# A change to a kernel

A Trainium2 kernel in raw Bass. Each change is traced through the code before it is run; then its result is given, and at the end why.

## The inputs

From the reference program:

~~~python
kernel_name = 'mk_pixart_resid_d1_seqx_r4_e6dc56'
~~~

The reference program's inputs, by name, type and shape:

~~~text
x: float32 [4, 512, 256]
cond_1024: float32 [4, 256]
ctx_1024: float32 [4, 512, 256]
mask_BxS_bf0: bool [4, 512]
mask_BxS2_bf0: bool [4, 512]
L0_xcond_n1_w: float32 [6, 512, 256]
L0_xcond_n1_b: float32 [6, 512]
L0_xcond_n2_w: float32 [6, 512, 256]
L0_xcond_n2_b: float32 [6, 512]
L0_xcond_n3_w: float32 [6, 512, 256]
L0_xcond_n3_b: float32 [6, 512]
L0_xcond_qkv_w: float32 [6, 768, 256]
L0_xcond_so_w: float32 [6, 256, 256]
L0_xcond_cq_w: float32 [6, 256, 256]
L0_xcond_ck_w: float32 [6, 256, 256]
L0_xcond_cv_w: float32 [6, 256, 256]
L0_xcond_co_w: float32 [6, 256, 256]
L0_xcond_f1_w: float32 [6, 1024, 256]
L0_xcond_f1_b: float32 [6, 1024]
L0_xcond_f2_w: float32 [6, 256, 1024]
L0_xcond_f2_b: float32 [6, 256]
L0_ffn_router_w: float32 [256, 8]
L0_ffn_router_b: float32 [8]
L0_ffn_w1: float32 [8, 256, 512]
L0_ffn_b1: float32 [8, 512]
L0_ffn_w2: float32 [8, 512, 256]
L0_ffn_b2: float32 [8, 256]
~~~

## The kernel

This version passes the check below. Parts that the changes do not touch are left out, as marked.

~~~python
from contextlib import ExitStack
import numpy as np
import concourse.bass as bass
from concourse import mybir
F32, BF16, U8, U32 = mybir.dt.float32, mybir.dt.bfloat16, mybir.dt.uint8, mybir.dt.uint32
ALU, ACT, AX = mybir.AluOpType, mybir.ActivationFunctionType, mybir.AxisListType.X
NL, D, H, DFF, HD = 6, 256, 16, 1024, 16
B, S = 4, 512
T = B * S
NE, FE, CAP = 8, 512, 640
P = 128
KD = D // P
TT = S // P
# ... lines 14 to 48 stand in the diff
    def __init__(self):
        self.layer = 0
    def at(self, count, per_layer):
        return count + self.layer * per_layer
    def jobs(self, k, per_job):
# ... lines 54 to 59 stand in the diff
    slot(1, p2=True, p1=True, tail=False, head=True)
    with eng.Fori(0, NL - 1) as layer:
        place.layer = layer
        for k in range(2, 2 + NJ):
            slot(k, p2=True, p1=True, tail=True, head=True)
    place.layer = NL - 2
    for k in range(2 + NJ, 2 * NJ):
        slot(k, p2=True, p1=True, tail=True, head=k + 1 < 2 * NJ)
# ... lines 68 to 71 left out
        sb = lambda name, shape, dt=F32: top.enter_context(nc.sbuf_tensor(name, shape, dt))
# ... lines 73 to 77 left out
        maskrow = sb("maskrow", [2 * B, S], BF16)
# ... lines 79 to 81 left out
def prepare(nc, a, x, mod, ident, identb, eps, maskrow):
    with ExitStack() as ctx:
        sb = lambda name, shape, dt=F32: ctx.enter_context(nc.sbuf_tensor(name, shape, dt))
        sem = lambda name: ctx.enter_context(nc.semaphore(name))
        NN = 3 * NL
# ... lines 87 to 98 left out
        ps = ctx.enter_context(nc.psum_tensor("pps", [P, 8, 512], F32))
# ... lines 100 to 208 left out
def layers(nc, a, x, mod, ident, identb, eps, maskrow):
    with ExitStack() as ctx:
        sb = lambda name, shape, dt=F32: ctx.enter_context(nc.sbuf_tensor(name, shape, dt))
        sem = lambda name: ctx.enter_context(nc.semaphore(name))
        wself = sb("wself", [P, 4, KD, D])
        wcross = sb("wcross", [P, 4, KD, D])
        wf1 = sb("wf1", [P, KD, DFF])
# ... lines 216 to 241 stand in the diff
        mv = sb("mv", [P, TT, 2])
        lnv = sb("lnv", [P, TT])
# ... lines 244 to 262 stand in the diff
        s_p1full = sem("scores_ready")
        s_p1free = sem("scores_reduced")
        s_p2full = sem("shifted_ready")
        s_prob = sem("probs_ready")
# ... lines 267 to 273 stand in the diff
        s_xnat = sem("normed_ready")
        s_rot = sem("rope_done")
        s_hi = sem("high_part_ready")
        s_r1 = sem("high_residual_ready")
        s_mid = sem("mid_part_ready")
        s_low = sem("low_part_ready")
        s_mpart = sem("shift_parts_ready")
# ... lines 281 to 314 stand in the diff
            start[k] = len(number)
            for at, names in sorted(slot_chunks(k).items()):
                for name in names:
                    number[(k, *name)] = len(number)
        assert start[2 + NJ] - start[2] == CHUNKS_PER_LAYER
# ... lines 320 to 336 stand in the diff
            return place.at(norm_index(k, what) + add, NJ + B)
        def norm_row(k, what):
            if what == "LT":
# ... lines 340 to 344 left out
        def _(sp):
# ... lines 346 to 353 left out
            def load_cross_ffn(k):
                for i in range(4):
                    sp.dma_start(wcross[:, i, :, :], at_layer("wcross", k)[:, i].rearrange("l (k p) o -> p (l k) o", p=P)).then_inc(s_wcross, 16)
                sp.dma_start(wf1[:, :, :], at_layer("f1T", k).rearrange("l (k p) o -> p (l k) o", p=P)).then_inc(s_wffn, 16)
                sp.dma_start(wf2[:, :, :], at_layer("f2T", k).rearrange("l (k p) o -> p (l k) o", p=P)).then_inc(s_wffn, 16)
                sp.dma_start(f1b[:, :], at_layer("f1b", k).rearrange("l p f -> p (l f)")).then_inc(s_wffn, 16)
# ... lines 360 to 398 stand in the diff
                    sp.wait_ge(s_full, side_done)
                    load_cross_ffn(k)
                if head and is_cross(k + 1):
                    wait_filled(sp, place, k, "HV", 1)
                    b = (k + 1) % B
                    sp.dma_start(ctxT[:, :, :], a["ctxT"].rearrange("(k p) n -> p k n", p=P)[:, :, b * S:(b + 1) * S]).then_inc(s_ctx, 16)
                if k % NJ == 6 and k < NJ:
                    sp.wait_ge(s_full, side_done)
                    load_self(k + NJ)
# ... lines 408 to 430 stand in the diff
                if j or w:
                    pool.wait_ge(s_mid, done)
                    pool.wait_ge(s_low, done)
# ... lines 434 to 448 stand in the diff
                    split(k, k + 1, 1)
                if tail and is_cross(k - 2):
                    j = k - 2
                    tiles = slice(TT * (j % B), TT * (j % B + 1))
                    pool.wait_ge(s_xnat, norms(place, k, "LT", 1))
                    pool.wait_ge(s_wffn, place.at(64 * (j // NJ + 1), 64))
                    nc.gpsimd.tensor_tensor(x[:, tiles, :], x[:, tiles, :], f2b[:, None, :].to_broadcast([P, TT, D]),
                                            ALU.add).then_inc(s_bias, 1)
            run_slots(pool, place, head0, slot)
        @blk.tensor
        def _(pe):
# ... lines 460 to 468 stand in the diff
                tr.then_inc(s_full, 1)
            def project_T(bank, w, act_T, m):
                for k in range(KD):
                    mm = nc.tensor.matmul(bank, w[:, k, m * P:(m + 1) * P], act_T[:, k, :], start=(k == 0), stop=(k == KD - 1))
                mm.then_inc(s_full, 1)
            def project(bank, w, act_T, t0, nk):
                for i in range(2):
                    t = t0 + i
                    for k in range(nk):
                        mm = nc.tensor.matmul(bank[:, i * D:(i + 1) * D], act_T[:, k, t * P:(t + 1) * P], w[:, k, :],
                                              start=(k == 0), stop=(k == nk - 1))
                mm.then_inc(s_full, 1)
            def side_work(k, what, c):
# ... lines 482 to 500 left out
                elif what in ("HQ", "HK", "HV"):
# ... lines 502 to 509 left out
                    src = ctxT if is_cross(j) and i > 0 else xnT
# ... lines 511 to 513 left out
                    else:
                        project(begin(k, what, c), w, src, 2 * c, KD)
                elif what == "M":
                    j = k - 1 if c == 1 else k
# ... lines 518 to 524 stand in the diff
                    th, cc = divmod(c, 4)
                    if c == 0:
                        wait_read(pe, place, k, "LT", 0)
                        wait_read(pe, place, k, "LT", 1)
                        pe.wait_ge(s_wffn, place.at(64 * ((k - 2) // NJ + 1), 64))
                    bank = begin(k, what, c)
                    for i in range(2):
                        f = 2 * cc + i
                        for kk in range(KD):
                            mm = nc.tensor.matmul(bank[:, i * D:(i + 1) * D], wf1[:, kk, f * P:(f + 1) * P],
                                                  nT[:, kk, th * (S // 2):(th + 1) * (S // 2)],
# ... lines 536 to 554 stand in the diff
                if kt == 0 and (j > 0 or u > 0):
# ... lines 556 to 594 stand in the diff
            place = Place()
            act.preload_act_table_set(EXP_SET)
            def exp(j, u, i):
                n = 4 * u + i
# ... lines 599 to 605 stand in the diff
                    wait_filled(act, place, k, "T1", 3)
                act.wait_ge(s_pv, place.jobs(j, 16) + 4 * g + 4)
                nc.scalar.activation(osum[:, g, :], psv[:, 0, :], ACT.Copy).then_inc(s_os, 1)
            def rstd_guess(k, what):
                act.wait_ge(s_var, norms(place, k, what, 1))
                nc.scalar.activation(lnv[:, :], mv[:, :, 1], ACT.Ln, bias=eps[:, 0:1]).then_inc(s_ln, 1)
                act.wait_ge(s_ln, norms(place, k, what, 1))
# ... lines 613 to 619 stand in the diff
                    g = mod[:, row + 3 * layer, c, b:b + 1]
                    be = mod[:, row + 3 * layer, KD + c, b:b + 1]
                else:
# ... lines 623 to 669 stand in the diff
                    modulate(-1, "HT", c)
                hi(0, 0)
                mid(0, 0)
                hi(0, 1)
# ... lines 674 to 705 stand in the diff
            place = Place()
            steps = [0]
            def step(ins):
                steps[0] += 1
                ins.then_inc(s_dve, 1)
                return steps[0]
            def wait_step(n):
                dve.wait_ge(s_dve, place.at(n, DVE_PER_LAYER))
            def stats(k, what, t):
                j = k - 2 if what == "LT" else k + 1
                if t == 0:
                    if what == "LT":
                        wait_read(dve, place, k, "O", 1)
                    elif steps[0]:
                        wait_step(steps[0])
                step(nc.vector.bn_stats(st[:, t, :], x[:, TT * (j % B) + t, :]))
            def aggregate(what):
                wait_step(steps[0])
                nc.vector.memset(fence_at[:, :], 0.0)
                for t in range(TT):
                    n = step(nc.vector.bn_aggr(mv[:, t, :], st[:, t, :]))
                wait_step(n)
                nc.vector.tensor_scalar(ve[:, :], mv[:, :, 1], EPS, None, ALU.add).then_inc(s_var, 1)
            def normalise(k, what):
                j = k - 2 if what == "LT" else k + 1
                dve.wait_ge(s_guess, norms(place, k, what, 1))
                wait_step(step(nc.vector.scalar_tensor_tensor(lnv[:, :], y0[:, :], -0.5, y0[:, :], ALU.mult, ALU.mult)))
                wait_step(step(nc.vector.tensor_tensor(lnv[:, :], lnv[:, :], ve[:, :], ALU.mult)))
                wait_step(step(nc.vector.scalar_tensor_tensor(y0[:, :], lnv[:, :], 1.5, y0[:, :], ALU.add, ALU.mult)))
            def normed(k, what, t):
                j = k - 2 if what == "LT" else k + 1
                ins = nc.vector.tensor_scalar(xnat[:, t, :], x[:, TT * (j % B) + t, :], mv[:, t, 0:1], y0[:, t:t + 1],
# ... lines 738 to 763 stand in the diff
                        if j == 0 and w == 0:
                            dve.wait_ge(s_table, 32)
                        else:
# ... lines 767 to 780 stand in the diff
                aggregate("HT")
                normalise(-1, "HT")
                for t in range(TT):
# ... lines 784 to 790 stand in the diff
                    steps_at_loop[0] = steps[0]
# ... lines 792 to 823 stand in the diff
            run_slots(dve, place, head0, slot)
def experts(nc, a, x, ident, eps, out):
    with ExitStack() as ctx:
        sb = lambda name, shape, dt=F32: ctx.enter_context(nc.sbuf_tensor(name, shape, dt))
        sem = lambda name: ctx.enter_context(nc.semaphore(name))
# ... lines 829 to 859 left out
        ps = ctx.enter_context(nc.psum_tensor("eps8", [P, 8, 512], F32))
# ... lines 861 to 1104 left out
def rope_tables():
    half = HD // 2
    inv = np.float32(1.0) / np.power(np.float32(10000.0), (np.arange(half, dtype=np.float32) / np.float32(half))).astype(np.float32)
    ang = (np.arange(S, dtype=np.float32)[:, None] * inv.astype(np.float32)).astype(np.float32)
    rows = np.repeat(ang.T, H, axis=0).astype(np.float64)
    return np.cos(rows).astype(np.float32), np.sin(rows).astype(np.float32)
def kernel(**inputs):
# ... lines 1112 to 1114 left out
    w = lambda n: g["L0_xcond_" + n]
    c = np.ascontiguousarray
# ... lines 1117 to 1122 stand in the diff
        "condT": c(g["cond_1024"].T),
        "ctxT": c(g["ctx_1024"].reshape(T, D).T),
        "mask": c(g["mask_BxS_bf0"].view(np.uint32)),
# ... lines 1126 to 1133 stand in the diff
        "f2b": c(w("f2_b")),
        "cos": cos,
# ... lines 1136 to 1150 left out
~~~

## The check

Each version is built for the chip and then run in the instruction-level simulator with its race detector on. The run must end, and the outputs must be finite and agree with the reference within bounds. A version can fail by a data race, a semaphore race, a deadlock, NaN or inf, wrong values, a read of memory that it has not written, or a refusal by the build. The simulator fills memory that was never written with NaN and refuses most reads of bytes that still belong to an earlier tile. The race detector takes semaphore waits and drains, with what follows from them, as order. Queue order serves between TensorE's matmuls and transposes, except in the row-tile case below; on another engine it does not order a compute instruction's write after an earlier compute instruction's read, whatever the distance. It also counts as data races, when nothing orders them, two engines on one PSUM bank and 32-partition quadrant, reads included; two matmuls from different row tiles of one tiling mode into one bank and quadrant; and two Pool instructions in which different Q7 cores both read or both write the same 16 partitions, the cores being counted from each operand's start partition. A wait on an engine's compute instruction covers its earlier compute instructions. Most reads of SBUF or PSUM bytes last written under another tensor's name are refused, padding included.

## Change 1, to the kernel above

~~~diff
--- before.py
+++ after.py
@@ -14,35 +14,37 @@
 NT = T // P
 NJ = 2 * B
 EPS = 1e-5
-RING1 = 3
 RING2 = 2
-CHUNK_STEPS = (0, 2)
-CHUNK_PLACES = {
-    "HV": [1, 3], "T1": [4, 5, 6, 7], "HT": [5, 6], "HQ": [7, 8], "HK": [10, 11],
-    "T2": [11, 12], "O": [13, 14], "LT": [19, 20],
+PAIRS = 32
+SHORT_PLACES = {
+    "HV": [1, 3], "T1": [2, 6, 9, 11], "HT": [5, 7], "HQ": [8, 10], "HK": [12, 14],
+    "T2": [16, 17], "O": [18, 20],
 }
-SHIFT_PLACES = (20, 4)
-FFN1_PLACES = (22, 28)
-FFN2_PLACES = (25, 31)
-NORM_STEPS = {
-    "HT": dict(stats=[0, 1, 2, 3], aggregate=4, newton=6, tiles=[6, 7, 8, 8]),
-    "LT": dict(stats=[30, 31, 32, 33], aggregate=34, newton=35, tiles=[35, 35, 35, 35]),
+LONG_PLACES = {
+    "T1": [1, 3, 5, 7], "HV": [2, 4], "HT": [6, 8], "T2": [9, 10], "HQ": [11, 14], "O": [12, 13],
+    "HK": [15, 16], "LT": [18, 19], "F1": [20, 21, 22, 23, 24, 25, 26, 27], "F2": [28, 29, 30, 31],
 }
-GUESS_PLACES = {"HT": 2, "LT": 18}
-SPLIT_PLACES = (10, 12, 16, 18)
-PV_STEP = 1
-LAST_COPY_STEP = 2
+SHIFT_PLACES = (19, 4)
+NORM_PLACES = {
+    "HT": dict(stats=[0, 0, 1, 1], aggregate=1, newton=3, tiles=[3, 3, 4, 4]),
+    "LT": dict(stats=[13, 13, 13, 13], aggregate=14, newton=16, tiles=[16, 16, 17, 17]),
+}
+GUESS_PLACES = {"HT": 2, "LT": 15}
+SHORT_SPLIT = (13, 15, 18, 20)
+LONG_SPLIT = (17, 19, 22, 23)
+GELU_PLACES = (24, 28)
 SLOT_UNITS = 16
 MASKED = -3.0e38
-Q_PARTS = (0, 0, 0, 1, 1, 2)
-K_PARTS = (0, 1, 2, 0, 1, 0)
+Q_PARTS = (0, 0, 1, 0, 1, 2)
+K_PARTS = (0, 1, 0, 2, 1, 0)
 NPROD = len(Q_PARTS)
-MASK_ROW = NPROD * HD
-SHIFT_ROW = MASK_ROW + 1
-ROWS = SHIFT_ROW + 2
+HALF = 64
+BLOCK = NPROD // 2 * HD
+FIRST_ROWS = BLOCK + 1
+ROWS = HALF + BLOCK + 2
 VROW = H * (HD + 1) + HD
 FT = DFF // P
-CHUNKS_PER_LAYER = 192
+CHUNKS_PER_LAYER = 200
 DVE_PER_LAYER = 196
 EXP_SET = "natural_log_exp_and_others"
 class Place:
@@ -54,6 +56,12 @@
         return self.at(k * per_job, NJ * per_job)
 def is_cross(k):
     return k % NJ >= B
+def head_of(g, i):
+    return H // 2 * (i // 2) + 2 * g + i % 2
+def first_rows(e):
+    return HALF * e
+def second_rows(e):
+    return HALF * (1 - e)
 def run_slots(eng, place, head0, slot):
     head0()
     slot(0, p2=False, p1=True, tail=False, head=True)
@@ -216,26 +224,27 @@
         wf2 = sb("wf2", [P, FT, D])
         f1b = sb("f1b", [P, FT])
         f2b = sb("f2b", [P, D])
-        qs = [sb(f"qstack{i}", [ROWS, H, S], BF16) for i in range(2)]
-        ks = [sb(f"kstack{i}", [ROWS, H, S], BF16) for i in range(2)]
-        parts = sb("parts", [P, 3, KD, S], BF16)
+        qs = [sb(f"qstack{i}", [P, H, S], BF16) for i in range(2)]
+        ks = [sb(f"kstack{i}", [P, H, S], BF16) for i in range(2)]
+        parts = [sb(f"parts{w}", [P, 2, KD, S], BF16) for w in range(2)]
+        low = sb("low", [P, KD, S], BF16)
         ropep = sb("ropep", [P, 4, S])
         rot = sb("rot", [P, KD, S])
         prob = sb("prob", [P, 8, S])
-        v = [sb(f"v{b}", [P, TT, VROW]) for b in range(B)]
+        v = [sb(f"v{b}", [P, TT, VROW]) for b in range(2)]
         xnT = sb("xnT", [P, KD, S])
-        xnat = sb("xnat", [P, TT, D])
         ctxT = sb("ctxT", [P, KD, S])
         osum = sb("osum", [P, 4, S])
         anat = sb("anat", [P, TT, D])
-        hT = sb("hT", [P, FT, S // 2])
-        aT = hT[:, 0:4, :].rearrange("p (k a) n -> p k (a n)", k=KD)
+        hT = [sb(f"hT{th}", [P, FT, S // 2]) for th in range(2)]
+        xnat = hT[1][:, 4:8, :]
+        aT = hT[0][:, 0:4, :].rearrange("p (k a) n -> p k (a n)", k=KD)
         nT = anat[:, :, :].rearrange("p (k a) n -> p k (a n)", k=KD)
         cos = sb("cos", [P, S])
         sin = sb("sin", [P, S])
         negmax = sb("negmax", [P, 2, TT, H // 2])
         mres = sb("mres", [P, 2, TT, H // 2])
-        mpart = sb("mpart", [P, 2, TT, 2, H // 2], BF16)
+        mpart = sb("mpart", [P, 2, TT, 2, 2, H // 4], BF16)
         mrow = sb("mrow", [16, 2, S], BF16)
         recip = sb("recip", [P, TT, H])
         st = sb("st", [P, TT, 6])
@@ -244,19 +253,20 @@
         y0 = sb("y0", [P, TT])
         ve = sb("ve", [P, TT])
         fence_at = sb("fence_at", [P, 1])
-        bounce = [nc.dram_tensor(f"bounce{i}", (3, D, S), BF16, kind="Internal").ap() for i in range(2)]
+        bounce = [nc.dram_tensor(f"bounce{i}", (NPROD, D, S), BF16, kind="Internal").ap() for i in range(2)]
         psum = lambda name, n: ctx.enter_context(nc.psum_tensor(name, [P, n, 512], F32))
-        ps1 = psum("ps1", RING1)
+        ps1 = psum("ps1", 4)
         ps2 = psum("ps2", RING2)
         psv = psum("psv", 1)
-        side = psum("side", 2)
+        side = psum("side", 1)
         s_wself = sem("wself_loaded")
         s_wcross = sem("wcross_loaded")
         s_wffn = sem("wffn_loaded")
         s_table = sem("tables_loaded")
         s_ctx = sem("context_loaded")
         s_bounce = [sem(f"bounce_written{i}") for i in range(2)]
-        s_stack = [sem(f"stack_loaded{i}") for i in range(2)]
+        s_first = [sem(f"first_rows_loaded{i}") for i in range(2)]
+        s_second = [sem(f"second_rows_loaded{i}") for i in range(2)]
         s_mload = [sem(f"shift_loaded{i}") for i in range(2)]
         s_init = sem("stack_ones_set")
         s_vones = sem("v_ones_set")
@@ -267,7 +277,8 @@
         s_pv = sem("pv_unit_done")
         s_os = sem("pv_group_copied")
         s_full = sem("chunk_filled")
-        s_read = [sem(f"chunk_read{i}") for i in range(2)]
+        s_read = sem("chunk_read")
+        s_gelu = sem("gelu_done")
         s_var = sem("variance_ready")
         s_ln = sem("log_ready")
         s_guess = sem("rstd_guess_ready")
@@ -281,34 +292,35 @@
         s_bias = sem("ffn_bias_added")
         s_dve = sem("dve_step")
         blk = ctx.enter_context(nc.Block())
-        STACK_DMAS = 16 * (2 * NPROD + 1)
+        FIRST_DMAS = 16 * 6
+        SECOND_DMAS = 16 * 4
+        PART_DMAS = 16 * NPROD
+        def is_ffn(k):
+            return k >= 2 and is_cross(k - 2)
         def slot_chunks(k):
             p2, p1 = 1 <= k <= 2 * NJ, k < 2 * NJ
             tail, head = k >= 2, k + 1 < 2 * NJ
-            ffn = tail and is_cross(k - 2)
+            places = LONG_PLACES if is_ffn(k) else SHORT_PLACES
             plan = {i: [] for i in range(2 * SLOT_UNITS)}
             if k == -1:
                 plan[0] = [(w, c) for w in ("HT", "HQ", "HK") for c in range(2)]
                 return plan
             def put(*names):
                 for name in names:
-                    for c, at in enumerate(CHUNK_PLACES[name]):
+                    for c, at in enumerate(places[name]):
                         plan[at].append((name, c))
             if tail:
                 put("T1", "T2", "O")
+            if p1:
+                put("HV")
+            if head:
+                put("HT", "HQ", "HK")
             if p2:
                 plan[SHIFT_PLACES[1]].append(("M", 1))
-            if head:
-                put("HT", "HQ", "HK")
-            if ffn:
-                put("LT")
             if p1:
                 plan[SHIFT_PLACES[0]].append(("M", 0))
-                put("HV")
-            if ffn:
-                for th in range(2):
-                    plan[FFN1_PLACES[th]] += [("F1", c) for c in range(4 * th, 4 * th + 4)]
-                    plan[FFN2_PLACES[th]].append(("F2", th))
+            if is_ffn(k):
+                put("LT", "F1", "F2")
             return plan
         number, start = {}, {}
         for k in range(-1, 2 * NJ + 2):
@@ -320,17 +332,9 @@
         def wait_filled(eng, place, k, what, c):
             eng.wait_ge(s_full, place.at(number[(k, what, c)] + 1, CHUNKS_PER_LAYER))
         def wait_read(eng, place, k, what, c):
-            n = number[(k, what, c)]
-            eng.wait_ge(s_read[n % 2], place.at(n // 2 + 1, CHUNKS_PER_LAYER // 2))
-        def bank_of(k, what, c):
-            n = number[(k, what, c)]
-            return side[:, n % 2, :], s_read[n % 2]
+            eng.wait_ge(s_read, place.at(number[(k, what, c)] + 1, CHUNKS_PER_LAYER))
         def cross_before(j):
             return (j // NJ) * B + max(0, j % NJ - B) if j > 0 else 0
-        def slot_of(j, n, ring):
-            return (n + (j % NJ if ring == 3 else 0)) % ring
-        def back_of(j, n, ring):
-            return (n - 2 if j % NJ or n > 1 else n - 1) if ring == 3 else n - 1
         def norm_index(k, what):
             return min(k + 1, 2 * NJ) + (what == "LT" and k + 1 < 2 * NJ) + cross_before(k - 2)
         def norms(place, k, what, add=0):
@@ -360,39 +364,58 @@
                 sp.dma_start(f2b[:, :], at_layer("f2b", k).to_broadcast([P, D])).then_inc(s_wffn, 16)
             def shift_rows(k, j, hf):
                 wait_read(sp, place, k, "M", hf)
-                for r in range(2):
-                    sp.dma_start(qs[j % 2][SHIFT_ROW + r:SHIFT_ROW + r + 1, 8 * hf:8 * hf + 8, :],
-                                 mrow[8 * r:8 * r + 8, hf, :]).then_inc(s_mload[hf], 16)
-            def write_parts(j):
-                for w in range(2):
-                    if j > 0 and w == 0:
-                        for hf in range(2):
-                            sp.wait_ge(s_stack[hf], place.jobs(j, STACK_DMAS))
-                    sp.wait_ge(s_low, place.jobs(j, 2) + w + 1)
-                    sp.dma_start(bounce[w].rearrange("r (t p) n -> p (r t) n", p=P),
-                                 parts[:, :, :, :].rearrange("p r t n -> p (r t) n")).then_inc(s_bounce[w], 16)
-            def load_stack(j, hf):
-                if hf == 0:
-                    for w in range(2):
-                        sp.wait_ge(s_bounce[w], place.jobs(j + 1, 16))
+                for e in range(2):
+                    at = second_rows(e) + BLOCK
+                    heads = slice(8 * e + 4 * hf, 8 * e + 4 * hf + 4)
+                    sp.dma_start(qs[j % 2][at:at + 2, heads, :], mrow[8 * e:8 * e + 8, hf, :]).then_inc(s_mload[hf], 16)
+            def write_part(j, w, part):
+                order = (Q_PARTS, K_PARTS)[w]
+                if part == 0 and w == 0 and j > 0:
+                    for hf in range(2):
+                        sp.wait_ge(s_first[hf], place.jobs(j, FIRST_DMAS))
+                        sp.wait_ge(s_second[hf], place.jobs(j, SECOND_DMAS))
+                sp.wait_ge((s_hi, s_mid, s_low)[part], place.jobs(j, 2) + w + 1)
+                for r in range(NPROD):
+                    if order[r] == part:
+                        src = low if part == 2 else parts[w][:, part, :, :]
+                        sp.dma_start(bounce[w][r].rearrange("(t p) n -> p t n", p=P), src[:, :, :]).then_inc(s_bounce[w], 16)
+            def load_first(j, hf):
                 if j >= 2:
                     sp.wait_ge(s_p2full, place.jobs(j - 2, 64) + 32 * (hf + 1))
-                heads = slice(8 * hf, 8 * hf + 8)
-                for w, (stack, order) in enumerate(((qs, Q_PARTS), (ks, K_PARTS))):
-                    for r, part in enumerate(order):
-                        sp.dma_start(stack[j % 2][HD * r:HD * (r + 1), heads, :],
-                                     bounce[w][part].rearrange("(c h) n -> c h n", h=H)[:, heads, :]).then_inc(s_stack[hf], 16)
                 row = j % NJ
-                sp.dma_start(ks[j % 2][MASK_ROW:MASK_ROW + 1, heads, :],
-                             maskrow[row:row + 1, None, :].to_broadcast([1, 8, S])).then_inc(s_stack[hf], 16)
+                for e in range(2):
+                    at = first_rows(e)
+                    heads = slice(8 * e + 4 * hf, 8 * e + 4 * hf + 4)
+                    for w, stack in enumerate((qs, ks)):
+                        sp.dma_start(stack[j % 2][at:at + BLOCK, heads, :],
+                                     bounce[w][0:NPROD // 2].rearrange("r (c h) n -> (r c) h n", h=H)[:, heads, :]).then_inc(s_first[hf], 16)
+                    sp.dma_start(ks[j % 2][at + BLOCK:at + BLOCK + 1, heads, :],
+                                 maskrow[row:row + 1, None, :].to_broadcast([1, 4, S])).then_inc(s_first[hf], 16)
+            def load_second(j, hf):
+                for e in range(2):
+                    at = second_rows(e)
+                    heads = slice(8 * e + 4 * hf, 8 * e + 4 * hf + 4)
+                    for w, stack in enumerate((qs, ks)):
+                        sp.dma_start(stack[j % 2][at:at + BLOCK, heads, :],
+                                     bounce[w][NPROD // 2:NPROD].rearrange("r (c h) n -> (r c) h n", h=H)[:, heads, :]).then_inc(s_second[hf], 16)
+            def write_and_load(j):
+                for part in range(3):
+                    write_part(j, 0, part)
+                write_part(j, 1, 0)
+                write_part(j, 1, 1)
+                write_part(j, 1, 2)
+                for w in range(2):
+                    sp.wait_ge(s_bounce[w], place.jobs(j + 1, PART_DMAS))
+                load_first(j, 0)
+                load_second(j, 0)
             def head0():
                 load_self(0)
                 sp.dma_start(cos[:, :], a["cos"]).then_inc(s_table, 16)
                 sp.dma_start(sin[:, :], a["sin"]).then_inc(s_table, 16)
-                sp.wait_ge(s_init, 2)
-                write_parts(0)
-                load_stack(0, 0)
-                load_stack(0, 1)
+                sp.wait_ge(s_init, 8)
+                write_and_load(0)
+                load_first(0, 1)
+                load_second(0, 1)
             def slot(k, p2, p1, tail, head):
                 side_done = place.at(start[k], CHUNKS_PER_LAYER)
                 if k % NJ == 2 and p1:
@@ -408,23 +431,28 @@
                 if p2:
                     shift_rows(k, k - 1, 1)
                 if k == 0:
-                    sp.wait_ge(s_init, 4)
+                    sp.wait_ge(s_init, 16)
                 if head:
-                    write_parts(k + 1)
-                    load_stack(k + 1, 0)
+                    write_and_load(k + 1)
                 if p1:
                     shift_rows(k, k, 0)
                 if head:
-                    load_stack(k + 1, 1)
+                    load_first(k + 1, 1)
+                    load_second(k + 1, 1)
             run_slots(sp, place, head0, slot)
         @blk.gpsimd
         def _(pool):
             place = Place()
             def stack_ones(i):
-                pool.memset(qs[i][MASK_ROW:ROWS, :, :], 1.0).then_inc(s_init, 1)
-                pool.memset(ks[i][MASK_ROW:ROWS, :, :], 1.0).then_inc(s_init, 1)
+                for e in range(2):
+                    heads = slice(8 * e, 8 * e + 8)
+                    first, second = first_rows(e) + 32, second_rows(e) + 32
+                    pool.memset(qs[i][first:first + 32, heads, :], 1.0).then_inc(s_init, 1)
+                    pool.memset(qs[i][second:second + 32, heads, :], 0.0).then_inc(s_init, 1)
+                    pool.memset(ks[i][first:first + 32, heads, :], 0.0).then_inc(s_init, 1)
+                    pool.memset(ks[i][second:second + 32, heads, :], 1.0).then_inc(s_init, 1)
             stack_ones(0)
-            pool.wait_ge(s_init, 2)
+            pool.wait_ge(s_init, 8)
             def split(k, j, w):
                 done = place.jobs(j, 2) + w
                 wait_read(pool, place, k, ("HQ", "HK")[w], 1)
@@ -434,15 +462,19 @@
                 nc.gpsimd.tensor_tensor(rot[:, 0, :], ropep[:, 0, :], ropep[:, 1, :], ALU.subtract).then_inc(s_rot, 1)
                 nc.gpsimd.tensor_tensor(rot[:, 1, :], ropep[:, 2, :], ropep[:, 3, :], ALU.add).then_inc(s_rot, 1)
                 pool.wait_ge(s_hi, done + 1)
-                nc.gpsimd.tensor_tensor(rot[:, :, :], rot[:, :, :], parts[:, 0, :, :], ALU.subtract).then_inc(s_r1, 1)
+                nc.gpsimd.tensor_tensor(rot[:, :, :], rot[:, :, :], parts[w][:, 0, :, :], ALU.subtract).then_inc(s_r1, 1)
                 pool.wait_ge(s_mid, done + 1)
-                nc.gpsimd.tensor_tensor(parts[:, 2, :, :], rot[:, :, :], parts[:, 1, :, :], ALU.subtract).then_inc(s_low, 1)
+                if w == 1:
+                    pool.wait_ge(s_bounce[0], place.jobs(j + 1, PART_DMAS))
+                elif j:
+                    pool.wait_ge(s_bounce[1], place.jobs(j, PART_DMAS))
+                nc.gpsimd.tensor_tensor(low[:, :, :], rot[:, :, :], parts[w][:, 1, :, :], ALU.subtract).then_inc(s_low, 1)
             def head0():
                 split(-1, 0, 0)
                 split(-1, 0, 1)
                 pool.wait_ge(s_low, 2)
                 stack_ones(1)
-                pool.wait_ge(s_init, 4)
+                pool.wait_ge(s_init, 16)
             def slot(k, p2, p1, tail, head):
                 if head:
                     split(k, k + 1, 0)
@@ -460,9 +492,9 @@
             place = Place()
             def begin(k, what, c):
                 n = number[(k, what, c)]
-                if n >= 2:
-                    pe.wait_ge(s_read[n % 2], place.at(n // 2, CHUNKS_PER_LAYER // 2))
-                return side[:, n % 2, :]
+                if n >= 1:
+                    pe.wait_ge(s_read, place.at(n, CHUNKS_PER_LAYER))
+                return side[:, 0, :]
             def transposes(bank, tiles):
                 for i, tile in enumerate(tiles):
                     tr = nc.tensor.transpose(bank[:, i * P:(i + 1) * P], tile, ident[:, :])
@@ -518,7 +550,7 @@
                     pe.wait_ge(s_mpart, place.jobs(j, 2) + c + 1)
                     bank = begin(k, what, c)
                     for t in range(TT):
-                        mm = nc.tensor.matmul(bank[0:16, t * P:(t + 1) * P], mpart[:, c, t, :, :].rearrange("p a b -> p (a b)"),
+                        mm = nc.tensor.matmul(bank[0:16, t * P:(t + 1) * P], mpart[:, c, t, :, :, :].rearrange("p e a b -> p (e a b)"),
                                               identb[:, :], start=True, stop=True)
                     mm.then_inc(s_full, 1)
                 elif what == "F1":
@@ -536,19 +568,23 @@
                                                   start=(kk == 0), stop=(kk == KD - 1))
                     mm.then_inc(s_full, 1)
                 elif what == "F2":
-                    wait_read(pe, place, k, "F1", 4 * c + 2)
-                    wait_read(pe, place, k, "F1", 4 * c + 3)
-                    project(begin(k, what, c), wf2, hT, 0, FT)
+                    th, t = divmod(c, 2)
+                    if t == 0:
+                        pe.wait_ge(s_gelu, place.at(2 * cross_before(k - 2) + th + 1, 2 * B))
+                    bank = begin(k, what, c)
+                    for f in range(FT):
+                        mm = nc.tensor.matmul(bank[:, 0:D], hT[th][:, f, t * P:(t + 1) * P], wf2[:, f, :], start=(f == 0), stop=(f == FT - 1))
+                    mm.then_inc(s_full, 1)
             def pass2(j, u, i):
                 g, kt = divmod(u, TT)
                 q, kk = qs[j % 2], ks[j % 2]
                 if u % 8 == 0 and i == 0:
+                    pe.wait_ge(s_second[u // 8], place.jobs(j + 1, SECOND_DMAS))
                     pe.wait_ge(s_mload[u // 8], place.jobs(j + 1, 32))
-                h, n = 4 * g + i, 4 * u + i
-                back = back_of(j, n, RING2)
+                h, n = head_of(g, i), 4 * u + i
                 if j > 0 or n >= RING2:
-                    pe.wait_ge(s_prob, place.jobs(j, 64) + back)
-                nc.tensor.matmul(ps2[:, slot_of(j, n, RING2), :], kk[:, h, kt * P:(kt + 1) * P], q[:, h, :],
+                    pe.wait_ge(s_prob, place.jobs(j, 64) + n - 1)
+                nc.tensor.matmul(ps2[:, n % RING2, :], kk[0:ROWS, h, kt * P:(kt + 1) * P], q[0:ROWS, h, :],
                                  start=True, stop=True).then_inc(s_p2full, 1)
             def pv(j, u):
                 g, kt = divmod(u, TT)
@@ -556,39 +592,45 @@
                     pe.wait_ge(s_os, place.jobs(j, 4) + g)
                 pe.wait_ge(s_prob, place.jobs(j, 64) + 4 * u + 4)
                 for i in range(4):
-                    h = 4 * g + i
-                    mm = nc.tensor.matmul(psv[32 * i:32 * i + 32, 0, :], v[j % B][:, kt, (HD + 1) * h:(HD + 1) * h + 32],
+                    h = head_of(g, i)
+                    mm = nc.tensor.matmul(psv[32 * i:32 * i + 32, 0, :], v[j % 2][:, kt, (HD + 1) * h:(HD + 1) * h + 32],
                                           prob[:, 4 * (u % 2) + i, :], start=(kt == 0), stop=(kt == TT - 1))
                 mm.then_inc(s_pv, 1)
-            def pass1(j, h, t):
-                if h % 8 == 0 and t == 0:
-                    pe.wait_ge(s_stack[h // 8], place.jobs(j + 1, STACK_DMAS))
-                q, kk = qs[j % 2], ks[j % 2]
-                n = TT * h + t
-                if j > 0 or n >= RING1:
-                    pe.wait_ge(s_p1free, place.jobs(j, 64) + back_of(j, n, RING1))
-                nc.tensor.matmul(ps1[:, slot_of(j, n, RING1), :], q[0:SHIFT_ROW, h, t * P:(t + 1) * P], kk[0:SHIFT_ROW, h, :],
-                                 start=True, stop=True).then_inc(s_p1full, 1)
+            def pass1(j, n):
+                m, t = divmod(n, TT)
+                if n % 16 == 0:
+                    pe.wait_ge(s_first[n // 16], place.jobs(j + 1, FIRST_DMAS))
+                if j > 0 or n >= 2:
+                    pe.wait_ge(s_p1free, place.jobs(j, PAIRS) + n - 1)
+                for e in range(2):
+                    rows = slice(first_rows(e), first_rows(e) + FIRST_ROWS)
+                    mm = nc.tensor.matmul(ps1[:, 2 * (n % 2) + e, :], qs[j % 2][rows, 8 * e + m, t * P:(t + 1) * P],
+                                          ks[j % 2][rows, 8 * e + m, :], start=True, stop=True)
+                mm.then_inc(s_p1full, 1)
             def head0():
                 for what, c in slot_chunks(-1)[0]:
                     side_work(-1, what, c)
-                pe.wait_ge(s_vones, B)
+                pe.wait_ge(s_vones, 2)
             def slot(k, p2, p1, tail, head):
                 plan = slot_chunks(k)
                 for u in range(SLOT_UNITS):
-                    for i in range(TT):
-                        if p1:
-                            pass1(k, u, i)
-                        if p2:
-                            pass2(k - 1, u, i)
-                        if i == PV_STEP:
-                            if u and p2:
-                                pv(k - 1, u - 1)
-                            elif u == 0 and tail:
-                                pv(k - 2, SLOT_UNITS - 1)
-                        if i in CHUNK_STEPS:
-                            for what, c in plan[2 * u + CHUNK_STEPS.index(i)]:
-                                side_work(k, what, c)
+                    if p2:
+                        pass2(k - 1, u, 0)
+                        pass2(k - 1, u, 1)
+                    for what, c in plan[2 * u]:
+                        side_work(k, what, c)
+                    if p1:
+                        pass1(k, 2 * u)
+                        pass1(k, 2 * u + 1)
+                    if u and p2:
+                        pv(k - 1, u - 1)
+                    elif u == 0 and tail:
+                        pv(k - 2, SLOT_UNITS - 1)
+                    if p2:
+                        pass2(k - 1, u, 2)
+                        pass2(k - 1, u, 3)
+                    for what, c in plan[2 * u + 1]:
+                        side_work(k, what, c)
             run_slots(pe, place, head0, slot)
         @blk.scalar
         def _(act):
@@ -599,7 +641,7 @@
                 act.wait_ge(s_p2full, place.jobs(j, 64) + n + 1)
                 if i == 0 and (j > 0 or u >= 2):
                     act.wait_ge(s_pv, place.jobs(j, 16) + u - 1)
-                nc.scalar.activation(prob[:, 4 * (u % 2) + i, :], ps2[:, slot_of(j, n, RING2), :], ACT.Exp,
+                nc.scalar.activation(prob[:, 4 * (u % 2) + i, :], ps2[:, n % RING2, :], ACT.Exp,
                                      scale=HD ** -0.5).then_inc(s_prob, 1)
             def copy_group(k, j, g):
                 if g == 0 and k >= 2:
@@ -613,7 +655,6 @@
                 nc.scalar.activation(y0[:, :], lnv[:, :], ACT.Exp, scale=-0.5).then_inc(s_guess, 1)
             def modulate(k, what, c):
                 wait_filled(act, place, k, what, c)
-                bank, read = bank_of(k, what, c)
                 row, b = norm_row(k, what)
                 layer = place.layer
                 if isinstance(layer, int):
@@ -623,47 +664,38 @@
                     i = layer * 3 + row
                     g = mod[:, bass.ds(i, 1), c, b:b + 1].rearrange("p a b -> p (a b)")
                     be = mod[:, bass.ds(i, 1), KD + c, b:b + 1].rearrange("p a b -> p (a b)")
-                nc.scalar.activation((nT if what == "LT" else xnT)[:, c, :], bank, ACT.Identity, scale=g, bias=be).then_inc(read, 1)
+                nc.scalar.activation((nT if what == "LT" else xnT)[:, c, :], side[:, 0, :], ACT.Identity, scale=g, bias=be).then_inc(s_read, 1)
             def hi(j, w):
-                done = place.jobs(j, 2) + w
                 act.wait_ge(s_rot, place.jobs(j, 4) + 2 * w + 2)
-                if w == 1:
-                    act.wait_ge(s_bounce[0], place.jobs(j + 1, 16))
-                elif j > 0:
-                    act.wait_ge(s_bounce[1], place.jobs(j, 16))
-                nc.scalar.activation(parts[:, 0, :, :], rot[:, :, :], ACT.Copy).then_inc(s_hi, 1)
+                if j > 0:
+                    act.wait_ge(s_bounce[w], place.jobs(j, PART_DMAS))
+                nc.scalar.activation(parts[w][:, 0, :, :], rot[:, :, :], ACT.Copy).then_inc(s_hi, 1)
             def mid(j, w):
                 act.wait_ge(s_r1, place.jobs(j, 2) + w + 1)
-                nc.scalar.activation(parts[:, 1, :, :], rot[:, :, :], ACT.Copy).then_inc(s_mid, 1)
+                nc.scalar.activation(parts[w][:, 1, :, :], rot[:, :, :], ACT.Copy).then_inc(s_mid, 1)
+            def gelu(k, th):
+                wait_read(act, place, k, "F1", 4 * th + 3)
+                nc.scalar.activation(hT[th][:, :, :], hT[th][:, :, :], ACT.Gelu).then_inc(s_gelu, 1)
+                act.preload_act_table_set(EXP_SET)
             def side_work(k, what, c):
+                bank = side[:, 0, :]
                 if what in ("HT", "LT"):
                     modulate(k, what, c)
                 elif what == "T2":
                     wait_filled(act, place, k, what, c)
-                    bank, read = bank_of(k, what, c)
-                    nc.scalar.activation(aT[:, c, :], bank, ACT.Copy).then_inc(read, 1)
+                    nc.scalar.activation(aT[:, c, :], bank, ACT.Copy).then_inc(s_read, 1)
                 elif what == "HV":
                     wait_filled(act, place, k, what, c)
-                    bank, read = bank_of(k, what, c)
-                    j = k
-                    dst = v[j % B][:, 2 * c:2 * c + 2, 0:H * (HD + 1)].rearrange("p t (h e) -> p t h e", h=H)[:, :, :, 0:HD]
-                    nc.scalar.activation(dst, bank.rearrange("p (t h d) -> p t h d", t=2, h=H), ACT.Copy).then_inc(read, 1)
+                    if k >= 2:
+                        act.wait_ge(s_pv, place.jobs(k - 1, 16))
+                    dst = v[k % 2][:, 2 * c:2 * c + 2, 0:H * (HD + 1)].rearrange("p t (h e) -> p t h e", h=H)[:, :, :, 0:HD]
+                    nc.scalar.activation(dst, bank.rearrange("p (t h d) -> p t h d", t=2, h=H), ACT.Copy).then_inc(s_read, 1)
                 elif what == "M":
                     j = k - 1 if c == 1 else k
                     wait_filled(act, place, k, what, c)
-                    bank, read = bank_of(k, what, c)
                     if j > 0:
                         act.wait_ge(s_mload[c], place.jobs(j, 32))
-                    nc.scalar.activation(mrow[:, c, :], bank[0:16, :], ACT.Copy).then_inc(read, 1)
-                elif what == "F1":
-                    wait_filled(act, place, k, what, c)
-                    bank, read = bank_of(k, what, c)
-                    for i in range(2):
-                        f = 2 * (c % 4) + i
-                        ins = nc.scalar.activation(hT[:, f, :], bank[:, i * D:(i + 1) * D], ACT.Gelu, bias=f1b[:, f:f + 1])
-                    ins.then_inc(read, 1)
-                    if c % 4 == 3:
-                        act.preload_act_table_set(EXP_SET)
+                    nc.scalar.activation(mrow[:, c, :], bank[0:16, :], ACT.Copy).then_inc(s_read, 1)
             def head0():
                 rstd_guess(-1, "HT")
                 for c in range(2):
@@ -674,32 +706,29 @@
                 mid(0, 1)
             def slot(k, p2, p1, tail, head):
                 plan = slot_chunks(k)
-                ffn = tail and is_cross(k - 2)
-                for u in range(SLOT_UNITS):
-                    for i in range(4):
-                        if p2:
-                            exp(k - 1, u, i)
-                            if i == PV_STEP and u and u % TT == 0:
-                                copy_group(k, k - 1, u // TT - 1)
-                        if tail and 4 * u + i == LAST_COPY_STEP:
+                ffn = is_ffn(k)
+                splits = LONG_SPLIT if ffn else SHORT_SPLIT
+                for at in range(2 * SLOT_UNITS):
+                    u, half = divmod(at, 2)
+                    if p2:
+                        exp(k - 1, u, 2 * half)
+                        exp(k - 1, u, 2 * half + 1)
+                    for what, c in plan[at]:
+                        side_work(k, what, c)
+                    if head and at == GUESS_PLACES["HT"]:
+                        rstd_guess(k, "HT")
+                    if ffn and at == GUESS_PLACES["LT"]:
+                        rstd_guess(k, "LT")
+                    if head and at in splits:
+                        step, n = divmod(splits.index(at), 2)[::-1]
+                        (hi, mid)[step](k + 1, n)
+                    if ffn and at in GELU_PLACES:
+                        gelu(k, GELU_PLACES.index(at))
+                    if half == 0:
+                        if u == 0 and tail:
                             copy_group(k, k - 2, TT - 1)
-                        if i not in CHUNK_STEPS:
-                            continue
-                        at = 2 * u + CHUNK_STEPS.index(i)
-                        for what, c in plan[at]:
-                            side_work(k, what, c)
-                        if head and at == GUESS_PLACES["HT"]:
-                            rstd_guess(k, "HT")
-                        if ffn and at == GUESS_PLACES["LT"]:
-                            rstd_guess(k, "LT")
-                        if head and at == SPLIT_PLACES[0]:
-                            hi(k + 1, 0)
-                        if head and at == SPLIT_PLACES[1]:
-                            mid(k + 1, 0)
-                        if head and at == SPLIT_PLACES[2]:
-                            hi(k + 1, 1)
-                        if head and at == SPLIT_PLACES[3]:
-                            mid(k + 1, 1)
+                        elif u and p2 and u % TT == 0:
+                            copy_group(k, k - 1, u // TT - 1)
             run_slots(act, place, head0, slot)
         @blk.vector
         def _(dve):
@@ -738,26 +767,28 @@
                                               ALU.subtract, ALU.mult)
                 if t == TT - 1:
                     ins.then_inc(s_xnat, 1)
-            def maximum(j, h, t):
-                n = TT * h + t
-                dve.wait_ge(s_p1full, place.jobs(j, 64) + n + 1)
-                nc.vector.tensor_reduce(negmax[:, h // 8, t, h % 8:h % 8 + 1], ps1[:, slot_of(j, n, RING1), :], AX, ALU.max,
+            def maximum(j, n):
+                m, t = divmod(n, TT)
+                dve.wait_ge(s_p1full, place.jobs(j, PAIRS) + n + 1)
+                out_at = negmax[:, m // 4, t, :].rearrange("p (e j) -> p e j", e=2)[:, :, m % 4:m % 4 + 1].rearrange("p e j -> p (e j)")
+                nc.vector.tensor_reduce(out_at, ps1[:, 2 * (n % 2):2 * (n % 2) + 2, :], AX, ALU.max,
                                         negate=True).then_inc(s_p1free, 1)
             def shift_parts(j, hf):
-                dve.wait_ge(s_p1free, place.jobs(j, 64) + 32 * (hf + 1))
-                wait_step(step(nc.vector.tensor_copy(mpart[:, hf, :, 0, :], negmax[:, hf, :, :])))
-                wait_step(step(nc.vector.tensor_tensor(mres[:, hf, :, :], negmax[:, hf, :, :], mpart[:, hf, :, 0, :], ALU.subtract)))
-                nc.vector.tensor_copy(mpart[:, hf, :, 1, :], mres[:, hf, :, :]).then_inc(s_mpart, 1)
+                dve.wait_ge(s_p1free, place.jobs(j, PAIRS) + 16 * (hf + 1))
+                by_side = lambda ap: ap[:, hf, :, :].rearrange("p t (e j) -> p t e j", e=2)
+                wait_step(step(nc.vector.tensor_copy(mpart[:, hf, :, :, 0, :], by_side(negmax))))
+                wait_step(step(nc.vector.tensor_tensor(by_side(mres), by_side(negmax), mpart[:, hf, :, :, 0, :], ALU.subtract)))
+                nc.vector.tensor_copy(mpart[:, hf, :, :, 1, :], by_side(mres)).then_inc(s_mpart, 1)
             def side_work(k, what, c):
-                if what not in ("T1", "HQ", "HK", "O", "F2"):
+                if what not in ("T1", "HQ", "HK", "O", "F1", "F2"):
                     return
                 wait_filled(dve, place, k, what, c)
-                bank, read = bank_of(k, what, c)
+                bank = side[:, 0, :]
                 if what == "T1":
                     heads = bank.rearrange("p (h e) -> p h e", h=H)
                     wait_step(step(nc.vector.reciprocal(recip[:, c, :], heads[:, :, HD])))
                     nc.vector.tensor_tensor(anat[:, c, :].rearrange("p (h d) -> p h d", h=H), heads[:, :, 0:HD],
-                                            recip[:, c, :, None].to_broadcast([P, H, HD]), ALU.mult).then_inc(read, 1)
+                                            recip[:, c, :, None].to_broadcast([P, H, HD]), ALU.mult).then_inc(s_read, 1)
                 elif what in ("HQ", "HK"):
                     j, w = k + 1, int(what == "HK")
                     if c == 0:
@@ -767,14 +798,24 @@
                             dve.wait_ge(s_rot, place.jobs(j, 4) + 2 * w)
                     first, second = (cos, sin) if c == 0 else (sin, cos)
                     nc.vector.tensor_tensor(ropep[:, c, :], bank, first[:, :], ALU.mult)
-                    nc.vector.tensor_tensor(ropep[:, 2 + c, :], bank, second[:, :], ALU.mult).then_inc(read, 1)
+                    nc.vector.tensor_tensor(ropep[:, 2 + c, :], bank, second[:, :], ALU.mult).then_inc(s_read, 1)
+                elif what == "F1":
+                    th, cc = divmod(c, 4)
+                    for i in range(2):
+                        f = 2 * cc + i
+                        ins = nc.vector.tensor_scalar(hT[th][:, f, :], bank[:, i * D:(i + 1) * D], f1b[:, f:f + 1], None, ALU.add)
+                    ins.then_inc(s_read, 1)
+                elif what == "F2":
+                    j = k - 2
+                    t = TT * (j % B) + c
+                    if c == 0:
+                        dve.wait_ge(s_bias, place.at(cross_before(j) + 1, B))
+                    nc.vector.tensor_tensor(x[:, t, :], x[:, t, :], bank[:, 0:D], ALU.add).then_inc(s_read, 1)
                 else:
                     j = k - 2
                     t0 = TT * (j % B) + 2 * c
-                    if what == "F2" and c == 0:
-                        dve.wait_ge(s_bias, place.at(cross_before(j) + 1, B))
                     nc.vector.tensor_tensor(x[:, t0:t0 + 2, :], x[:, t0:t0 + 2, :], bank.rearrange("p (t d) -> p t d", t=2),
-                                            ALU.add).then_inc(read, 1)
+                                            ALU.add).then_inc(s_read, 1)
             def head0():
                 for t in range(TT):
                     stats(-1, "HT", t)
@@ -784,7 +825,7 @@
                     normed(-1, "HT", t)
                 for what, c in slot_chunks(-1)[0]:
                     side_work(-1, what, c)
-                for b in range(B):
+                for b in range(2):
                     nc.vector.memset(v[b][:, :, :], 1.0).then_inc(s_vones, 1)
             def slot(k, p2, p1, tail, head):
                 if k == 2:
@@ -792,32 +833,30 @@
                 if k == 2 + NJ:
                     assert steps[0] - steps_at_loop[0] == DVE_PER_LAYER, steps[0] - steps_at_loop[0]
                 plan = slot_chunks(k)
-                ffn = tail and is_cross(k - 2)
-                for u in range(SLOT_UNITS):
-                    for i in range(TT):
-                        if p1:
-                            maximum(k, u, i)
-                            if u == 8 and i == 1:
-                                shift_parts(k, 0)
-                        at = 4 * u + i
-                        for what, wanted in (("HT", head), ("LT", ffn)):
-                            steps_of = NORM_STEPS[what]
-                            if not wanted:
-                                continue
-                            if at in steps_of["stats"]:
-                                stats(k, what, steps_of["stats"].index(at))
-                            if at == steps_of["aggregate"]:
-                                aggregate(what)
-                            if at == steps_of["newton"]:
-                                normalise(k, what)
-                            for t in range(TT):
-                                if at == steps_of["tiles"][t]:
-                                    normed(k, what, t)
-                        if i not in CHUNK_STEPS:
+                ffn = is_ffn(k)
+                for at in range(2 * SLOT_UNITS):
+                    u, half = divmod(at, 2)
+                    if half == 1 and p1:
+                        maximum(k, 2 * u)
+                        maximum(k, 2 * u + 1)
+                        if u == 8:
+                            shift_parts(k, 0)
+                    for what, c in plan[at]:
+                        side_work(k, what, c)
+                    for what, wanted in (("HT", head), ("LT", ffn)):
+                        places = NORM_PLACES[what]
+                        if not wanted:
                             continue
-                        at = 2 * u + CHUNK_STEPS.index(i)
-                        for what, c in plan[at]:
-                            side_work(k, what, c)
+                        for t in range(TT):
+                            if at == places["stats"][t]:
+                                stats(k, what, t)
+                        if at == places["aggregate"]:
+                            aggregate(what)
+                        if at == places["newton"]:
+                            normalise(k, what)
+                        for t in range(TT):
+                            if at == places["tiles"][t]:
+                                normed(k, what, t)
                 if p1:
                     shift_parts(k, 1)
             steps_at_loop = [0]
@@ -1117,6 +1156,7 @@
     T_ = lambda m: m.transpose(0, 2, 1)
     order = np.arange(D).reshape(H, 2, HD // 2).transpose(1, 2, 0).reshape(-1)
     qkv = w("qkv_w")
+    inner = np.concatenate([head_of(g, i) * HD + np.arange(HD) for g in range(H // 4) for i in range(4)])
     cos, sin = rope_tables()
     arrays = {
         "x": c(g["x"].reshape(T, D)),
@@ -1126,8 +1166,8 @@
         "mask2": c(g["mask_BxS2_bf0"].view(np.uint32)),
         "nwT": c(np.stack([T_(w(f"n{i}_w")) for i in (1, 2, 3)], axis=1).reshape(3 * NL, D, 2 * D)),
         "nb": c(np.stack([w(f"n{i}_b") for i in (1, 2, 3)], axis=1).reshape(3 * NL, 4, P).transpose(2, 0, 1)),
-        "wself": c(np.stack([T_(qkv[:, order]), T_(qkv[:, D + order]), T_(qkv[:, 2 * D:]), T_(w("so_w"))], axis=1)),
-        "wcross": c(np.stack([T_(w("cq_w")[:, order]), T_(w("ck_w")[:, order]), T_(w("cv_w")), T_(w("co_w"))], axis=1)),
+        "wself": c(np.stack([T_(qkv[:, order]), T_(qkv[:, D + order]), T_(qkv[:, 2 * D:]), T_(w("so_w"))[:, inner]], axis=1)),
+        "wcross": c(np.stack([T_(w("cq_w")[:, order]), T_(w("ck_w")[:, order]), T_(w("cv_w")), T_(w("co_w"))[:, inner]], axis=1)),
         "f1T": c(T_(w("f1_w"))),
         "f2T": c(T_(w("f2_w"))),
         "f1b": c(w("f1_b").reshape(NL, FT, P).transpose(0, 2, 1)),
~~~

### Trace

1. The hunks in order.
- Constants: `RING1` and the step tables go. `SHORT_PLACES`, `LONG_PLACES`, `NORM_PLACES`, `GELU_PLACES` and the split tables come. Product order, `HALF`=64, `BLOCK`=48, `FIRST_ROWS`=49, `ROWS`=114, `CHUNKS_PER_LAYER`=200.
- Helpers: `head_of`, `first_rows`, `second_rows`.
- Tensors: stacks of 128 rows, `parts` in two, `low`, two `v`, two `hT`, `xnat` inside `hT[1]`, `mpart` with a side dimension.
- `bounce` with six products. PSUM: `ps1` 4, `ps2` 2, `psv` 1, `side` 1.
- Semaphores: `s_first`, `s_second`, a single `s_read`, `s_gelu`.
- `slot_chunks` order; `wait_read`; `slot_of` and `back_of` removed.
- SP: `shift_rows`, `write_part`, `load_first`, `load_second`.
- Pool: memsets, bounce waits in `split`.
- PE: `begin`, `M`, `F2`, `pass2`, `pv`, paired `pass1`, loop order in `slot`.
- ACT: `exp` bank, `hi`/`mid`, `gelu`, `HV` wait, a loop over `at`.
- DVE: paired `maximum`, `shift_parts`, `F1`, `F2`, a loop over `at`.
- Host: `inner` permutes output weights.

2. Space. Per partition, `parts`+`low` go from 6144 to 10240 bytes, `hT` adds 8192, two `v` tensors save 9216 and `xnat` saves 4096: net -1024 for these. PSUM is 4+2+1+1 = 8 banks, exactly the eight there are.

3. Are all stack rows that pass2 reads written, and do the spare ones cancel? For e=0, rows 32..63 get q=1, k=0 and rows 96..127 get q=0, k=1. Data then covers 0..47 and 64..111, mask goes to k row 48, shift to q rows 112 and 113. Rows 49..63 give 1*0. For e=1 the mask is k row 112, row 113 gives 1*0, shift is q rows 48 and 49, and rows 50..63 give 0*1. Rows 0:114 are complete. SP waits `s_init` 8, then 16, before the loads.

4. Do the two matmuls of a pair share a bank? `ps1[:, 2 * (n % 2) + e, :]` gives row tile 0 the even banks and row tile 64 the odd ones, so two row tiles never meet in a bank. Pair n waits for `s_p1free` n-1, which frees pair n-2. For j>0 and n=0 it is 32j-1, the release of pair 30. The bank reuse holds.

5. Reduction and shift. `out_at` is [P,2] with step 4, from [P,2,512]. The M rows come out as 8e+4a+j, and `mrow[8e:8e+8]` flattens to [2,4,512] in the same order. The source and destination shapes differ in rank, as the earlier [8,S] to [1,8,S] did; element counts agree at 4096.

6. Semaphore totals. `s_first` gets 2*(2+1)=6 DMAs per half and job, `s_second` 4, `s_bounce[w]` 6. All waits use full totals, and SP waits for the previous job's totals before any new increment. The single `s_read` is serial, since `begin` for chunk n waits for n reads. Is 200 right? Eight slots of 18 give 144, four FFN slots add 14 each: 200. DVE steps: 8*(11+4+4)+4*11 = 196, agreeing with the assert.

7. Split buffers. `low` for w=1 waits for `s_bounce[0]` of the same job. SP issues the three q parts without needing any k part, so no cycle arises there. `hi` waits for last job's `s_bounce[w]` before it overwrites `parts[w]`.

8. Aliases. `xnat` in `hT[1]` is written at places 3..4 and 16..17, and read by HT and LT transposes. F1 writes those bytes at 26 and 27, after DVE has waited for later fills. Next slot's HT tiles follow DVE's wait for F2 chunk 3. These accesses are ordered.

9. Now the moved T1 places against the waits on T1. The untouched line inside `copy_group`, under `if g == 0 and k >= 2:`, is `wait_filled(act, place, k, "T1", 3)`. Formerly T1 stood at 4..7, all before unit 4. `SHORT_PLACES` now has `"T1": [2, 6, 9, 11]`, so T1 chunk 3 is filled at place 11, in the second half of PE unit 5. Where does ACT wait for it? The new loop calls `copy_group(k, k - 1, u // TT - 1)` with half=0; u=4 gives at=8, g=0. Can PE get from place 8 to place 11 while ACT stands at 8?

10. Take slot 2, j=1 for pass2. `is_ffn(2)` asks `is_cross(0)`, which is false, so the short table applies and tail is true. Before the copy at at=8, ACT has issued exp for units 0..3 (16) and for unit 4, i=0,1: 18 in all. `s_prob` stands at 64+18 = 82. Everything ACT does after this, exp (4,2) included, is behind the wait on its in-order queue.

11. PE in unit 4: `pass2(1,4,2)` has n=18 and waits for 64+17=81, met. `pass2(1,4,3)` has n=19 and waits for 82, met. T1 chunk 2 at place 9 can fill once HQ chunk 0 at 8 is read by DVE. Then unit 5 begins with `pass2(1,5,0)`: n=20, waiting for `s_prob >= 64 + 19` = 83. Only 82 can be reached. Place 11 lies behind this wait, in the same unit after `pass2` calls 2 and 3.

12. Could another increment release either side? `s_full` is raised only by PE chunks in order, and T1,3 needs its own number plus one; chunks HQ,1 at 10 and T1,3 at 11 have not been issued. `s_prob` is raised only by `exp` on ACT. Thus ACT waits for PE's T1,3, and PE waits for ACT's nineteenth exp of the job. It is a closed cycle in every schedule. In addition `pv` unit 4, in PE unit 5, would need `s_os` from that very copy.

13. Does the long table escape? There T1 is at 1,3,5,7, before 8, so FFN slots are sound. Slot 0 never calls `copy_group`, and slot 1 skips the wait through `k >= 2`. The first meeting is slot 2, the first trip of the loop.

14. Weighing. Nothing in slots -1 to 1 gives a race or unwritten read: stacks and bounce waits are closed above. The rank mismatch in the shift DMA is a small build risk. The cycle in slot 2 between `copy_group` and `pass2` is certain from printed lines, so the forecast is that the run stops there in a deadlock.

Verdict before the run: it deadlocks (chance of passing: 4 in 100).

### Result

The version deadlocked.

~~~text
DeadlockException: Deadlock detected!
simulate(): machine quiescent with 9 timeline(s) still parked — deadlock:
  Core 0: PE waits for ACT, ACT waits for PE.
  The program has branches, so an instruction said to be still to come may never run.
  Core 0: PE is stuck at I-3457 (Matmult, kernel.py:587): probs_ready (Sem135) is 82 and must be >= 83. ACT I-15224 (Activation, kernel.py:644) adds 1 on each pass of its loop, and ACT is stuck in that loop at I-32041; 959 more instructions would add to it.
  Core 0: ACT is stuck at I-32041 (FusedRegOps, just before kernel.py:650): chunk_filled (Sem138) is 34 and must be >= 36. PE I-3158 (Matmult, kernel.py:510) adds 1 on each pass of its loop, and PE is stuck in that loop at I-3457; 374 more instructions would add to it.
  Core 0: PL is stuck at I-30607 (FusedRegOps, just before kernel.py:462): chunk_read (Sem139) is 34 and must be >= 35. ACT I-15259 (Activation, kernel.py:692) adds 1 on each pass of its loop, and ACT is stuck in that loop at I-32041; 374 more instructions would add to it.
  Core 0: SP is stuck at I-531 (DMACopy, kernel.py:381): high_part_ready (Sem146) is 6 and must be >= 7. ACT I-15541 (Activation, kernel.py:672) would add 1, but comes 26 instructions after I-32041, where ACT is stuck; 25 more ins
~~~

## Trying a fix

Steps 9 to 11 found this fault. In the message, PE's 82 against 83 is `pass2(1,5,0)` waiting for `s_prob`; ACT's 34 against 36 is `copy_group` waiting for T1 chunk 3, two chunks ahead. PL's and SP's waits follow from ACT's stop.

~~~diff
--- before.py
+++ after.py
@@ -18,5 +18,5 @@
 PAIRS = 32
 SHORT_PLACES = {
-    "HV": [1, 3], "T1": [2, 6, 9, 11], "HT": [5, 7], "HQ": [8, 10], "HK": [12, 14],
+    "HV": [1, 3], "T1": [2, 4, 6, 7], "HT": [5, 7], "HQ": [8, 10], "HK": [12, 14],
     "T2": [16, 17], "O": [18, 20],
 }
~~~

T1 chunk 3 is now issued at place 7, before ACT's copy at place 8, as in the long table. Places 4 and 7 each hold two chunks, with T1 first on every engine; the serial `s_read` still admits them in order. The count stays 18 per short slot, and T1 still follows the last group's copy at place 0. The remaining risk is a later race or wrong value that the deadlock hid. Chance of passing: 77 in 100.

The patched version passed the check.

The run confirms the deadlock gone and shows no second fault behind it; the patched version was not run on a chip. It cures the fault: T1,3 is issued before either wait, and no wait is added or removed. It gives up some spreading: places 4 and 7 of the short table hold two chunks each on the one `side` bank, while 9 and 11 hold none. The long table needs no change. T1's branch on PE is among the left-out lines.

## Why change 1 failed

Each engine takes its instructions in order, so a chunk that ACT waits for must stand ahead of any PE wait for an exp behind that ACT wait. Before the change, T1 at places 4 to 7 kept to this. A chip would hang too (not run): the Trainium skill's page "Debugging Trainium Hangs" names unsatisfiable semaphore waits as a cause.

The trace in hindsight. The forecast before the first run was right, and steps 9 to 11 decided it. The 34 filled chunks also bear out step 12: HQ,1 and T1,3 had not been issued.

The `s_os` edge that step 12 adds is a second arm of the same deadlock. The patched version keeps that wait, but there it closes no cycle, because the copy can run. The doubt in step 14 about the rank mismatch in the shift DMA is settled for the build and the simulator, since the patched version keeps those lines and passed.

To carry over. When a change moves chunks within a software-pipelined slot, list every wait on a moved chunk, including those in untouched helpers. For each, check that the producer can issue the chunk without any increment that the waiting engine gives only after that wait, directly or through another engine.
